# A change to a kernel

A Trainium2 kernel in raw Bass. Each change is traced through the code before it is run; then its result is given, and at the end why.

## The inputs

From the reference program:

~~~python
kernel_name = 'mk_adaln_ffn_d1_seqx_r2_033c92'
~~~

The reference program's inputs, by name, type and shape:

~~~text
x: float32 [32, 128, 2048]
condB_codebook: float32 [32]
L0_cond_weight: float32 [2048, 2048]
L0_cond_scale_log: float32 [2048, 16, 1]
L0_cond_lora_A: float32 [64, 2048]
L0_cond_lora_B: float32 [2048, 64]
L0_ffn_W_base: float32 [2048, 2048]
L0_ffn_b_base: float32 [2048]
L0_ffn_A_w: float32 [16, 2048]
L0_ffn_B_w: float32 [2048, 16]
L0_ffn_router_w: float32 [8, 2048]
L0_ffn_cores: float32 [8, 16, 16]
~~~

## The kernel

This version passes the check below. Parts that the changes do not touch are left out, as marked.

~~~python
import numpy as np
from contextlib import ExitStack
import concourse.bass as bass
import concourse.mybir as mybir
F32 = mybir.dt.float32
F32R = mybir.dt.float32r
I32 = mybir.dt.int32
U8 = mybir.dt.uint8
ALU = mybir.AluOpType
ACT = mybir.ActivationFunctionType
AXX = mybir.AxisListType.X
D = 2048
H = D // 2
NB = 16
NQ = 2 * NB
NT = 32
NE = 8
NR = 16
XW = NE + NR
DX = D + XW
NC = 32
NJ = NC - 1
NP = 7
NV = NJ - NP
NA, MK = NP - 1, NV - 1
# ... lines 26 to 31 stand in the diff
NCH = 5
GROW = float(2.0 ** 100)
FULL = 255.0
NG = len(GROUP)
FIRST = tuple(sum(GROUP[:g]) for g in range(NG + 1))
GC_BEFORE = tuple(NCH * sum(n - 1 for n in GROUP[1:max(g, 1)]) for g in range(NG))
LAST = NG - 1
N0 = GROUP[0]
NMAX = max(GROUP)
NF, FINAL_WHOLE, FINAL_LEVELS = 5, 2, (2, 5, 6)
UNTIL_TOKENS, UNTIL_WEIGHTS = (16, 24, 32), (0, 18, 26, 32)
RAW = 2 * NMAX + 3
HIGH = 2 * NMAX
NM = 5
NS = NB * NCH
RING = 6
AHEAD = 3
ACT_CHUNKS, DVE_CHUNKS = (0, 1, 2), (3, 4)
PER_SLOT = tuple(len(range(p, NT, 3)) for p in range(3))
PER_RING = tuple(len(range(r, NS, RING)) for r in range(RING))
HOME = (2, 2, 0, 0, 1, 1)
GUEST = {4: 2, 5: 0}
GUEST_LAST = {2: 0, 3: 1, 10: 0, 11: 1}
RELEASED = (NS - 4, NS - 2, NS)
QUAD = ((1, 4), (5, 4), (9, 4), (13, 3))
# ... lines 57 to 60 left out
PAIRS = NT // 2
HX = DX // 2
SEG = ((832, HX), (624, 832), (416, 624), (208, 416), (0, 208))
# ... lines 64 to 66 left out
FACTOR = {1: ("A11", 0), 2: ("A12", 1), 3: ("S4", 2), 4: ("A22", 3), 5: ("S1", 4), 6: ("S2", 5), 7: ("S3", 6)}
TARGET = {1: (0, 0), 2: (0, 0), 3: (0, 1), 4: (1, 0), 5: (1, 1), 6: (0, 1), 7: (1, 1)}
ORDER = ((1, 2), (5, 2), (1, 1), (6, 2), (3, 2), (1, 0), (7, 2), (5, 1), (6, 1), (5, 0), (6, 0), (3, 1), (7, 1), (3, 0),
         (7, 0), (2, 2), (2, 1), (2, 0), (4, 2), (4, 1), (4, 0))
NPR = len(ORDER)
# ... lines 72 to 86 stand in the diff
    return next(g for g in range(NG) if FIRST[g] <= b < FIRST[g + 1])
def startup():
# ... lines 89 to 106 left out
class Background:
    def __init__(self):
# ... lines 109 to 115 stand in the diff
            yield ("effect", self.q)
            self.q, self.j = self.q + 1, 0
# ... lines 118 to 121 left out
    def levels(self, until, share, consumed):
        left = NV * (until - self.q) - self.j
        for _ in range(max(0, left - int(self.total * (1 - share)))):
            yield from self.level(consumed)
    def begin(self, until):
        self.total = NV * (until - self.q) - self.j
def weights_of(g, back):
    until = UNTIL_WEIGHTS[g]
# ... lines 130 to 141 left out
def tokens_of(g, back):
    until = UNTIL_TOKENS[g]
    back.begin(until)
    for t in range(NT):
        for c in range(NCH):
            yield ("chunk", g, t, c)
            if c == 2 and t + 2 < NT:
                yield ("x_split", g, t + 2)
# ... lines 150 to 155 stand in the diff
        yield ("copied", n, i)
        yield ("formed", n, i)
    if k == OPERANDS_AT[-1]:
        yield ("lowered", n)
# ... lines 160 to 165 stand in the diff
            yield ("small_factors", s - 8)
        if s in LOW_AT:
# ... lines 168 to 180 left out
        after = {4: (("peak", a),), 5: (("pair_high", p + 1), ("pair_sums", p + 1)), 6: (("weigh", a), ("peak", b)),
                 8: (("weigh", b),), 9: (("turn", a),), 11: (("mix", a),), 12: (("sharpen", a),),
                 13: (("sums_high", p + 1), ("pair_low", p + 1)), 14: (("turn", b),), 15: (("mix", b), ("second", p, 0)),
                 16: (("sharpen", b),), 17: (("second", p, 1), ("first_done", p)),
                 18: (("second", p, 2),), 19: (("second", p, 3),)}
# ... lines 186 to 191 left out
def walk():
    yield from startup()
    back = Background()
# ... lines 195 to 201 stand in the diff
    def __init__(self, nc, ctx):
        self.nc = nc
        self.top = -(-nc.sbuf_base // 32) * 32
        at_op = self.space(288)
        raw = [self.space(H * 4) for _ in range(RAW)]
        self.wr = [self.put(f"wr{r}", at, H) for r, at in enumerate(raw)]
        self.wl = [self.put(f"wl{r}", at, H, F32R) for r, at in enumerate(raw)]
        self.wh = [self.take(f"wh{r}", H, F32R) for r in range(HIGH)]
        at_wh = self.top - HIGH * H * 4
        self.lbh = self.put("lbh", at_wh, D, F32R)
        self.lb = self.put("lb", at_wh + 8192, D)
        self.lbl = self.put("lbl", at_wh + 8192, D, F32R)
        self.ds = [self.put(f"ds{k}", at_wh + 16384 + 4096 * k, H) for k in range(NDS)]
# ... lines 215 to 222 stand in the diff
        at_v = self.top + NMAX * 512
        self.xh = [self.take(f"xh{p}", NMAX * 128, F32R) for p in range(3)]
        self.vh = self.put("vh", at_v, H, F32R)
        at_p = [self.space(DX * 4) for _ in range(3)]
        self.part = [self.put(f"part{p}", at, DX) for p, at in enumerate(at_p)]
# ... lines 228 to 242 left out
        self.pp = self.take("pp", H)
        self.tm = [self.take("tm0", H), self.put("tm1", at_v, H)]
        self.mk = [self.take(f"mk{k}", H, U8) for k in range(NM)]
        self.mp = [self.take(f"mp{k}", H, U8) for k in range(2)]
# ... lines 247 to 254 left out
        self.th = self.take("th", NJ)
        self.bj = self.take("bj", NJ)
        self.dj = self.take("dj", NJ)
        self.d0 = self.take("d0", 1)
# ... lines 259 to 264 stand in the diff
        both = [[self.put(f"op{kp}{k}", ops[kp][k], DX, F32R) for k in range(7)] for kp in range(2)]
        self.oh = [[t[:, 0:HX] for t in ts] for ts in both]
        self.ol = [[t[:, HX:DX] for t in ts] for ts in both]
# ... lines 268 to 288 left out
        def bank(name, n=1):
            return ctx.enter_context(nc.psum_tensor(name, [128, n * 512], F32))[:]
        self.acc = bank("acc", 2)
        self.pd = bank("pd")
# ... lines 293 to 298 stand in the diff
        if s in GUEST:
            p = GUEST[s]
            return self.xw[p], self.xl[p], self.xh[p]
        return self.kw[s % RING], self.kl[s % RING], self.kh[s % RING]
    def put(self, name, at, n, dtype=F32, rows=128):
        return self.nc.alloc_sbuf_tensor_at(name, [rows, n], dtype, offset=at)[:]
    def space(self, size):
        at = self.top
        self.top += -(-size // 32) * 32
        return at
    def take(self, name, n, dtype=F32):
        return self.put(name, self.space(n * (1 if dtype is U8 else 4)), n, dtype)
def grouped(t, a):
    return t.rearrange("p (a i) -> p a i", a=a)
def quarter(t, i, j):
    return t[:, 512 * i:512 * (i + 1)].rearrange("p (a j i) -> p a j i", a=2, j=2)[:, :, j, :]
def per_group(t, g0, n):
    return t[:, g0:g0 + n].unsqueeze(2).to_broadcast([128, n, 128])
def width(c):
    return CUT[c + 1] - CUT[c]
def cols(c):
    return slice(CUT[c], CUT[c + 1])
# ... lines 321 to 327 left out
def halves(t):
    return t.rearrange("p (h i) -> p h i", h=2)
def read_before(i):
    same = [j for j in range(NPR) if ORDER[j][1] == ORDER[i][1] and (ORDER[j][0] in (2, 3, 5)) == (ORDER[i][0] in (2, 3, 5))]
    return same[same.index(i) - 1] - (NPR if i == same[0] else 0)
def added_before(i):
    same = [j for j in range(i) if ORDER[j][1] == ORDER[i][1] and TARGET[ORDER[j][0]] == TARGET[ORDER[i][0]]]
# ... lines 335 to 341 left out
def slot_round(g, t):
    return 16 * (g * PER_SLOT[t % 3] + t // 3 + 1)
# ... lines 344 to 346 left out
def wait_consumed(e, S, q):
# ... lines 348 to 352 left out
    else:
        e.wait_ge(S["used"], NS * g)
def wait_final_row(e, S, k):
    if k in (0, 1, 4):
        r = FINAL_ROW + min(k, 2)
# ... lines 358 to 370 stand in the diff
    late += [(q, j) for q in range(2 * N0, NQ) for j in range(5, NV, 3)]
    return dict(zip(late, range(NDELTA)))
DELTA_AT = delta_places()
LAST_DELTA = max(DELTA_AT)
def lora_columns(Q):
    first = 128 * (Q == 0)
# ... lines 377 to 432 left out
    cb, cn, th, dj, sm, u = R.cb, R.cn, R.th, R.dj, R.sm, R.u
# ... lines 434 to 468 left out
def sync_program(e, R, S, io, part, delta, out):
    def raw(q):
# ... lines 471 to 476 stand in the diff
        e.wait_ge(S["lal"], Q)
        if Q == 1:
            e.wait_ge(S["pd"], NARROW)
        e.dma_start(R.la[:, 0:128 * n], io["la"][:, 128 * first:128 * (first + n)]).then_inc(S["la"], 16)
    def delta_out(n):
        ot, p = n % 16, n // 2 % NDS
        first, many = QUAD[n // 16]
# ... lines 484 to 496 left out
        at = r % NB if r < FINAL_ROW + 2 else FINAL_ROW % NB + 4
        e.dma_start(R.rows[r % 3], io["wb"][at]).then_inc(S[f"r{r % 3}"], 16)
    def final_row(k):
        if k >= NF:
            e.wait_ge(S["row"], FINAL_ROW + k - NF + 1)
        e.dma_start(R.fr[k % NF], io["wb"][FINAL_ROW % NB + k]).then_inc(S[f"f{k}"], 16)
    def weight(g, s):
        r, c, t, w = s % RING, s // NB, s % NB, slot_width(g, s)
        if s >= RING:
# ... lines 506 to 516 stand in the diff
        if g == LAST:
            first = 2 * (HX - SEG[c % NCH][1])
            e.dma_start(R.ring(s, True)[0][:, 0:w], io["ws"][t][:, first:first + w]).then_inc(S[f"k{r}"], 16)
# ... lines 520 to 531 stand in the diff
        else:
# ... lines 533 to 540 stand in the diff
            e.wait_ge(S["bw0"], 1)
        if n < 3:
            e.dma_start(R.bw[32 * n:32 * n + NR, :], io["bw"]).then_inc(S["bw"], 16)
        elif n < 5:
            k = 64 * (n - 3) + NR
            e.dma_start(R.bw[k:k + 1, :], io["b"]).then_inc(S["bb"], 16)
        else:
            k = 32 * (n - 5)
            if n == 5:
                e.wait_ge(S["cr0"], 1)
# ... lines 551 to 557 stand in the diff
            e.wait_ge(S["ps"], NPR * (p - 1))
        a, n = FIRST[LAST] * 128, 512
        for k in range(2):
            e.dma_start(R.px[p % 2][:, n * k:n * (k + 1)], io["x"][2 * p + k][:, a:a + n]).then_inc(S[f"xs{p % 2}"], 16)
# ... lines 562 to 595 left out
    e.dma_start(R.idn, io["id"]).then_inc(S["id"], 16)
# ... lines 597 to 599 left out
        row(r)
    for ev in walk():
# ... lines 602 to 608 stand in the diff
                if n % 2:
                    delta_out(n)
# ... lines 611 to 649 left out
        elif what == "chunk":
            g, t, c = at
# ... lines 652 to 667 stand in the diff
            p = at[0]
            if p + 1 < PAIRS:
# ... lines 670 to 680 left out
def tensor_program(e, R, S):
# ... lines 682 to 694 left out
        at, ot = unit_at(n), slice(n % 16 * 128, (n % 16 + 1) * 128)
        first, last = lora_columns(n // 16)
# ... lines 697 to 728 left out
    def final(k):
        b = N0 - 1
        at, kh = slice(k * 128, (k + 1) * 128), R.rh[k % 3]
        for c in range(NCH):
# ... lines 733 to 750 left out
            if k == NB // 2 - 1:
                if own(b, c):
                    done = one(bank, b, c)
                done.then_inc(S["g0"], 1)
        if k < NB // 2 - 1:
            done.then_inc(S["row"], 1)
# ... lines 757 to 763 stand in the diff
            b, v = FIRST[g] + i, c * n + i
            q = 2 * b + h
            bank = R.m[v % NCH]
# ... lines 767 to 779 left out
            if i == n - 1:
                done.then_inc(S["used"], 1)
            elif t == NB - 1:
                done.then_inc(S["gc"], 1)
    def last_slot(s):
        kp, at, t = s // NS, s // NB, s % NB
# ... lines 786 to 791 stand in the diff
            b, v = FIRST[LAST] + 2 * kp + i, 2 * at + i
            q, o = 2 * b + h, b * 128 - HX
            bank = R.m[v % NCH]
# ... lines 795 to 806 left out
            done = e.matmul(bank[:, 0:2 * w], low, kh, start=False, stop=t == NB - 1 and not one)
            if one:
                done = e.matmul(bank[:, w + c0 - a:w + c1 - a], R.idn, R.idn[:, c0 - o:c1 - o], start=False, stop=True)
        done.then_inc(S["used"], 1)
    def product(g, t, c, stop):
# ... lines 812 to 818 stand in the diff
            done = e.matmul(R.m[c][:, 0:w], xl, gh, start=False, stop=stop and k == n - 1)
        return done
    def ready(g, t, c):
        if t == 0:
            n = GROUP[g]
            if g == 0:
# ... lines 825 to 830 stand in the diff
            at = 256 * (int(name[1]) - 1) + 128 * kp
            return R.pxh[s][:, 768 + at:768 + at + 128], R.psl[s][:, at:at + 128]
        low = 512 + 256 * kp + 128 if name == "A22" else at
# ... lines 834 to 845 left out
        bank = chain[r][:, 0:c1 - c0]
# ... lines 847 to 857 left out
        for kp in range(2):
# ... lines 859 to 906 left out
    for ev in walk():
        what, at = ev[0], ev[1:]
# ... lines 909 to 915 left out
        elif what == "slot":
            if at[0] == LAST:
                last_slot(at[1])
            else:
# ... lines 920 to 925 stand in the diff
            second(*at)
# ... lines 927 to 930 left out
def scalar_program(e, R, S):
# ... lines 932 to 946 left out
        at, p, ot, many = unit_at(n), n // 2 % NDS, n % 2 * 128, QUAD[n // 16][1]
# ... lines 948 to 953 left out
    def unit(q, j):
# ... lines 955 to 959 left out
        else:
            if m >= NM:
                e.wait_ge(S["ac"], summed((m - NM) // MK, (m - NM) % MK + 1))
            e.activation(R.mk[m % NM], w, ACT.Identity, bias=R.bj[:, j:j + 1], scale=GROW).then_inc(S["mk"], 1)
        if j in mask_places(q):
            i = mask_places(q).index(j)
            k = NP * q + i
# ... lines 967 to 972 stand in the diff
            e.wait_ge(S["pd"], UNITS)
            e.wait_ge(S["lal"], len(QUAD))
            for p in range(NDS):
# ... lines 976 to 981 stand in the diff
        e.wait_ge(S["we"], 2 * N0)
        e.activation(R.vh[:, at], R.wr[raw_of(2 * N0 - 1)][:, at], ACT.Copy).then_inc(S["vh"], 1)
# ... lines 984 to 988 left out
    def weight(g, s):
        r, w = s % RING, slot_width(g, s)
        e.wait_ge(S[f"k{r}"], k_landed(g, s))
        kw, _, kh = R.ring(s, g == LAST)
        e.activation(kh[:, 0:w], kw[:, 0:w], ACT.Copy).then_inc(S["gh"], 1)
# ... lines 994 to 997 left out
    def chunk_out(g, c):
        n = GROUP[g]
        for i in range(n):
# ... lines 1001 to 1003 left out
            else:
                e.wait_ge(S["used"], NS * (g - 1) + NB * (c + 1))
# ... lines 1006 to 1013 stand in the diff
        e.wait_ge(S["mc"], NCH * t + c + 1)
        e.activation(R.part[t % 3][:, cols(c)], R.m[c][:, 0:width(c)], ACT.Copy).then_inc(S["ea"], 1)
    def low_weights(k):
        at = slice(512 * k, 512 * (k + 1))
# ... lines 1018 to 1024 left out
        kp, (a, z) = n // NCH, SEG[n % NCH]
# ... lines 1026 to 1070 left out
    for ev in walk():
        what, at = ev[0], ev[1:]
# ... lines 1073 to 1103 left out
        elif what == "chunk":
            g, t, c = at
            if g == 0 and (c - 1) in ACT_CHUNKS:
                evacuate(t, c - 1)
# ... lines 1108 to 1113 stand in the diff
            copied(*at)
        elif what == "pair_high":
# ... lines 1116 to 1124 left out
def vector_program(e, R, S):
    def lora_a(Q):
        (c0, c1), lo = lora_columns(Q), slice(64, 128)
# ... lines 1128 to 1145 left out
    for _ in book:
# ... lines 1147 to 1189 left out
        q, at = 2 * N0 - 1, slice(FINAL_WHOLE * 128, H)
# ... lines 1191 to 1196 left out
    def low_part(k, c, bank, count):
        e.wait_ge(S["hi"], count)
        e.tensor_tensor(R.gl[k][:, cols(c)], bank[:, 0:width(c)], R.gh[k][:, cols(c)].bitcast(F32),
                        ALU.subtract).then_inc(S["lo"], 1)
    def evacuate(g, t, c):
        p = R.part[t % 3][:, cols(c)]
        if g == 0 and c in DVE_CHUNKS:
            if t >= 3 and c == DVE_CHUNKS[0]:
# ... lines 1205 to 1215 stand in the diff
        kw, kl, kh = R.ring(s, g == LAST)
        e.tensor_tensor(kl[:, 0:w], kw[:, 0:w], kh[:, 0:w].bitcast(F32),
                        ALU.subtract).then_inc(S["gl"], 1)
    def formed(n, i):
        kp, (c0, c1) = n // NCH, SEG[n % NCH]
# ... lines 1221 to 1224 left out
            e.tensor_tensor(R.ol[kp][k][:, c0:c1], bank, R.oh[kp][k][:, c0:c1].bitcast(F32), ALU.subtract).then_inc(S["ol"], 1)
# ... lines 1226 to 1249 left out
        before = added_before(i)
        if before is not None:
            e.wait_ge(S["rd"], NPR * p + before + 1)
        at = R.pq[k][:, c0:c1]
# ... lines 1254 to 1256 left out
        at = R.pq[pair_part(t)][:, second_cols(u)]
# ... lines 1258 to 1288 left out
    for ev in walk():
        what, at = ev[0], ev[1:]
# ... lines 1291 to 1315 left out
        elif what == "chunk":
# ... lines 1317 to 1319 left out
            elif t:
                evacuate(g, t - 1, NCH - 1)
# ... lines 1322 to 1332 stand in the diff
        elif what == "slot":
            g, s = at
# ... lines 1335 to 1352 left out
def gpsimd_program(e, R, S):
    def normalise(q):
        w, d = R.wr[raw_of(q)], R.dl[q % 2]
        e.wait_ge(S[f"w{raw_of(q)}"], 16 * (q // RAW + 1))
        if q == 1:
            e.wait_ge(S["dl"], NARROW)
        else:
            e.wait_ge(S[f"dq{q % 2}"], 16 * (q // 2))
        e.tensor_tensor(w, w, d, ALU.add).then_inc(S["wg"], 1)
        e.wait_ge(S["wg"], q + 1)
        e.wait_ge(S["es"], SCALE_FIRST if q < 2 else SCALE_READY)
        e.tensor_tensor(grouped(w, 8), grouped(w, 8), per_group(R.rs, 8 * q, 8), ALU.mult).then_inc(S["n"], 1)
# ... lines 1365 to 1367 left out
        e.tensor_scalar(R.pp, R.mp[NP * q % 2], R.dj[:, NV:NV + 1], R.cn[:, 0:1], ALU.mult, ALU.add).then_inc(S["tm"], 1)
    def spare_scaled(q, i):
        k = NP * q + i
        e.wait_ge(S["mp"], k + 1)
        if k == 0:
            e.wait_ge(S["bk"], BOOK_READY)
        if q >= 2 * N0:
            e.wait_ge(S["pp"], NA * q + i - 1)
        elif i in (2, 3):
            e.wait_ge(S["pp"], NA * q + 1)
        elif i > 3:
            e.wait_ge(S["pp"], NA * q + i - 2)
        elif q:
            e.wait_ge(S["pp"], NA * q + i - 1)
        e.tensor_scalar(R.tm[scaled_level(q, i)], R.mp[k % 2], R.dj[:, NV + i:NV + i + 1], 0.0 if i else R.cn[:, 0:1],
                        ALU.mult, ALU.add).then_inc(S["tm"], 1)
    def spare_added(q, i):
# ... lines 1385 to 1393 left out
        first = R.tm[scaled_level(q, 0)] if i == 1 and q < 2 * N0 else R.pp
        e.tensor_tensor(R.pp, first, R.tm[scaled_level(q, i)], ALU.add).then_inc(S["pp"], 1)
    def effective(q):
        w = R.wr[raw_of(q)]
        e.wait_ge(S["cl"], q + 1)
        e.tensor_tensor(grouped(w, 8), grouped(w, 8), per_group(R.sc, 8 * q, 8), ALU.mult).then_inc(S["ws"], 1)
# ... lines 1400 to 1413 stand in the diff
            e.wait_ge(S["th"], 4 * n + i + 1)
            e.tensor_tensor(R.ol[kp][k][:, c0:c1], R.tt[:, 208 * i:208 * i + c1 - c0], R.oh[kp][k][:, c0:c1].bitcast(F32),
                            ALU.subtract).then_inc(S["tl"], 1)
    def pair_sums(p):
        s = p % 2
        a11, a12, a21, a22 = (quarter(R.px[s], k // 2, k % 2) for k in range(4))
        s1, s2, s3, s4 = (grouped(R.ps[s][:, 256 * k:256 * (k + 1)], 2) for k in range(4))
# ... lines 1421 to 1429 left out
        x, xl, xh = R.px[s], R.pxl[s], R.pxh[s]
# ... lines 1431 to 1447 left out
        at = slice(h * H, (h + 1) * H)
# ... lines 1449 to 1453 left out
    for ev in walk():
        what, at = ev[0], ev[1:]
        if what == "unit":
            q, j = at
            if j in SPARE_AT:
# ... lines 1459 to 1465 stand in the diff
                elif i == 0:
# ... lines 1467 to 1472 left out
                else:
# ... lines 1474 to 1480 stand in the diff
        elif what == "effect":
# ... lines 1482 to 1488 left out
        elif what == "split":
            split(*at)
# ... lines 1491 to 1498 stand in the diff
            pair_sums(*at)
        elif what == "pair_low":
            pair_low(*at)
def build(nc, io, out):
    part = nc.dram_tensor("part", [NT, 128, DX], F32, kind="Internal").ap()
    delta = nc.dram_tensor("delta", [NB, 128, D], F32, kind="Internal").ap()
    with ExitStack() as ctx:
        R = Room(nc, ctx)
        S = {name: ctx.enter_context(nc.semaphore(f"s_{name}")) for name in COMPUTE}
# ... lines 1508 to 1548 left out
    io = {k: nc.dram_tensor(f"in_{k}", a.shape, F32, kind="ExternalInput").ap() for k, a in arrays.items()}
# ... lines 1550 to 1553 left out
~~~

## The check

Each version is built for the chip and then run in the instruction-level simulator with its race detector on. The run must end, and the outputs must be finite and agree with the reference within bounds. A version can fail by a data race, a semaphore race, a deadlock, NaN or inf, wrong values, a read of memory that it has not written, or a refusal by the build. The simulator fills memory that was never written with NaN and refuses most reads of bytes that still belong to an earlier tile. The race detector takes semaphore waits and drains, with what follows from them, as order. Queue order serves between TensorE's matmuls and transposes, except in the row-tile case below; on another engine it does not order a compute instruction's write after an earlier compute instruction's read, whatever the distance. It also counts as data races, when nothing orders them, two engines on one PSUM bank and 32-partition quadrant, reads included; two matmuls from different row tiles of one tiling mode into one bank and quadrant; and two Pool instructions in which different Q7 cores both read or both write the same 16 partitions, the cores being counted from each operand's start partition. A wait on an engine's compute instruction covers its earlier compute instructions. Most reads of SBUF or PSUM bytes last written under another tensor's name are refused, padding included.

## Change 1, to the kernel above

~~~diff
--- before.py
+++ after.py
@@ -26,6 +26,7 @@
 SPARE_AT = (0, 3, 6, 10, 13, 16, 19)
 FIRST_AT, EARLY_AT = (1, 3, 5, 8, 11, 14, 17), (0, 1, 3, 6, 10, 13, 16)
 NORM_AT, SPLIT_EVERY = 8, 6
+ON_SCALAR = tuple(range(18, 24)) + tuple(range(26, 32))
 GROUP = (4, 4, 4, 4)
 FINAL_ROW = NB * GROUP[0] - NB // 2
 CUT = (0, 384, 768, 1152, 1664, DX)
@@ -72,15 +73,28 @@
 OPERANDS_AT = (1, 2, 3, 4, 5)
 LOW_AT, PAIR_AT = (40, 43, 56, 59), (104, 121)
 SECOND = (506, 4)
+SW = 448
+REST = (HX - SW) // 3 * 2
+MIX = (("prod", 1), ("prod", 2), ("rest", 0, 0), ("prod", 6), ("rest", 0, 1), ("prod", 5), ("rest", 0, 2), ("prod", 7),
+       ("prod", 3), ("rest", 1, 0), ("prod", 4), ("rest", 1, 1), ("rest", 1, 2))
+MIXED = (1, 2)
+MIX_FIRST, MIX_LAST = 1, PAIRS - 2
+NMIX = MIX_LAST - MIX_FIRST + 1
+SUM_SLOT = {4: 0, 6: 1, 5: 2, 3: 3}
+SPARE_RAW = {1: (3, 4, 2), 2: (0, 1, 10)}
+SPLITS = {1: tuple(range(8, 16)), 2: (16, 18, 20, 22, 17, 19, 21, 23), 3: (24, 26, 25, 27, 28, 29, 30, 31)}
+SPLIT_POS = {q: 8 * (g - 1) + k for g, qs in SPLITS.items() for k, q in enumerate(qs)}
+LATE_SPLITS = {20: 28, 24: 29, 28: 30, 32: 31}
 COMPUTE = (
     "es", "bk", "lbh", "lbl", "lah", "lal", "pd", "dl", "wg", "n", "mk", "mp", "ac", "tm", "pp", "cl", "ws", "we", "wh", "wl",
     "row", "fs", "fa", "vh", "vl", "rh", "rl", "g0", "hi", "lo", "used", "gc", "gh", "gl", "xh", "xl", "mc", "ea", "ed",
     "bw0", "bshi", "bs", "cr0", "s1", "s0",     "mx", "nm", "ex", "sm", "rc", "pr", "z", "pz", "zt", "pm", "mh", "ml",
+    "br", "bh", "bl", "qs", "qh", "ql",
     "oh", "ol", "xe", "tt", "th", "tl", "ys", "yh", "yl", "ps", "rd", "lw", "lr",
 )
 LOADS = (
     "sl", "lb0", "lb1", "lb2", "la0", "cb", "id", "la", "ds0", "ds1", "ds2", "dq0", "dq1", *(f"w{r}" for r in range(RAW)), "r0", "r1", "r2", "f2", "f3", "f5", "f6", "f7",
-    *(f"k{r}" for r in range(RING)), "x0", "x1", "x2", "pi0", "pi1", "pi2", "po0", "po1", "po2",
+    *(f"k{r}" for r in range(RING)), "x0", "x1", "x2", "x3", "pi0", "pi1", "pi2", "po0", "po1", "po2",
     *(f"pj{k}" for k in range(5)), *(f"ou{k}" for k in range(5)), "xs0", "xs1", "bw", "bb", "cr",
 )
 def group_of(b):
@@ -109,7 +123,7 @@
         self.q, self.j, self.split = 2 * N0, 1 + len(FINAL_LEVELS), 2 * N0
     def level(self, consumed):
         yield ("unit", self.q, self.j)
-        if self.j % SPLIT_EVERY == SPLIT_EVERY - 1 and (self.q, self.j) > LAST_DELTA:
+        if self.j % SPLIT_EVERY == SPLIT_EVERY - 1 and (self.q, self.j) > LAST_DELTA and self.split < 2 * FIRST[2]:
             yield from self.splits(min(self.q, self.split + 1), consumed)
         self.j += 1
         if self.j == NV:
@@ -150,6 +164,48 @@
             yield from back.levels(until, min(1.0, (NCH * t + c + 1) / (NT * NCH - 7)), 2 * FIRST[g + 1])
     yield from back.splits(2 * FIRST[g + 2], 2 * FIRST[g + 1])
     yield ("close", g)
+def mixed_tokens_of(g, back):
+    until = UNTIL_TOKENS[g]
+    back.begin(until)
+    costs = [unit_columns(u) for u in UNITS_OF[g]]
+    total, passed = sum(costs) - 7 * NCH * width(0), 0
+    for k, u in enumerate(UNITS_OF[g]):
+        p, at = u[0], k - PAIR_FIRST[g][u[0]]
+        yield ("mul", g, k)
+        if at == 0:
+            yield ("fetch", g, p)
+        if p == 0 and at in (0, 1, 2):
+            yield ("spread", g, at)
+        if p == 0 and at in (1, 2, 3, 4):
+            yield ("spread_high", g, at - 1)
+            yield ("spread_low", g, at - 1)
+        if p + 1 < PAIRS:
+            if at == 3:
+                yield ("x_split", g, 2 * p + 2)
+            if at == 4:
+                yield ("x_split", g, 2 * p + 3)
+                yield ("more", g, p)
+            if at == 5 and mixed(p + 1):
+                yield ("token_sums", g, p + 1)
+            if at == 6:
+                yield ("x_low", g, 2 * p + 2)
+            if at == 7:
+                yield ("x_low", g, 2 * p + 3)
+            if at == 9 and mixed(p + 1):
+                yield ("token_sums_high", g, p + 1)
+                yield ("token_sums_low", g, p + 1)
+        elif at < 8:
+            if g + 1 < LAST or at < 4:
+                yield ("split", SPLITS[g + 1][at])
+        if at == (9 if mixed(p) else 5):
+            yield ("half_done", g, p)
+        if p == PAIRS - 1 and at == 6:
+            yield ("next_weights", g)
+        if p == PAIRS - 1 and at == 8:
+            yield ("next_rounded", g)
+        passed += costs[k]
+        yield from back.levels(until, min(1.0, passed / total), 0)
+    yield ("close", g)
 def operand_steps(n, k):
     if k in OPERANDS_AT:
         i = OPERANDS_AT.index(k)
@@ -160,6 +216,10 @@
 def last_weights():
     for s in range(NSL):
         yield ("slot", LAST, s)
+        if s == 4:
+            yield ("cleared",)
+        if s in LATE_SPLITS:
+            yield ("split", LATE_SPLITS[s])
         if s >= NB:
             yield from operand_steps(s // NB - 1, s % NB)
         if 8 <= s < 16:
@@ -195,7 +255,9 @@
     for g in range(NG):
         if g:
             yield from weights_of(g, back)
-        if g < LAST:
+        if g in MIXED:
+            yield from mixed_tokens_of(g, back)
+        elif g < LAST:
             yield from tokens_of(g, back)
     yield from last_tokens()
 class Room:
@@ -215,8 +277,8 @@
         self.la = self.put("la", at_wh + 28672, 640)
         at_g = [self.top + k * 4 * DX for k in (N0 - 1, NMAX + N0 - 1)]
         at_first = self.top
-        self.gh = [self.take(f"gh{k}", DX, F32R) for k in range(NMAX)]
-        self.gl = [self.take(f"gl{k}", DX, F32R) for k in range(NMAX)]
+        self.gah, self.gal = self.take("gh", NMAX * DX, F32R), self.take("gl", NMAX * DX, F32R)
+        self.gh, self.gl = ([t[:, DX * k:DX * (k + 1)] for k in range(NMAX)] for t in (self.gah, self.gal))
         at_x = [self.space(NMAX * 512) for _ in range(3)]
         self.xw = [self.put(f"xw{p}", at, NMAX * 128) for p, at in enumerate(at_x)]
         self.xl = [self.put(f"xl{p}", at, NMAX * 128, F32R) for p, at in enumerate(at_x)]
@@ -259,6 +321,17 @@
         self.sm = self.take("sm", 2)
         assert self.top <= nc.sbuf_usable_end
         self.tmp = self.put("tmp", at_x[0], 1536)
+        self.sum_raw = [self.put(f"tr{k}", at_wh + 3584 * k, 2 * SW) for k in range(4)]
+        self.sum_h = [self.put(f"th{k}", at_wh + 3584 * k, 2 * SW, F32R) for k in range(4)]
+        self.sum_f = [self.put(f"tf{k}", at_wh + 14336 + 3584 * k, 2 * SW) for k in range(4)]
+        self.sum_l = [self.put(f"tl{k}", at_wh + 14336 + 3584 * k, 2 * SW, F32R) for k in range(4)]
+        self.sf = self.put("sf", at_wh + 28672, 1024)
+        self.fourth, self.sh, self.sl = {}, {}, {}
+        for g, (x, h, l) in SPARE_RAW.items():
+            self.fourth[g] = (self.put(f"xw3{g}", raw[x], 512), self.put(f"xl3{g}", raw[x], 512, F32R),
+                              self.put(f"xh3{g}", raw[x] + 2048, 512, F32R))
+            self.sh[g] = self.put(f"sh{g}", raw[h], 1024, F32R)
+            self.sl[g] = self.put(f"sl{g}", raw[l], 1024, F32R)
         row, r0 = 4 * DX, raw[0]
         ops = [[at_first + k * row for k in range(7)],
                [at_first + 7 * row, at_dl, at_op, at_op + row, at_op + 2 * row, r0 + 44864, r0 + 44864 + row]]
@@ -293,6 +366,9 @@
         self.m = [bank(f"m{c}") for c in range(NCH)]
         self.pz, self.pm, self.second = self.acc[:, 0:128], self.acc[:, 128:256], (self.acc[:, 512:1024], self.acc[:, 0:512])
         self.chain_a, self.chain_b = (self.m[2], self.m[1], self.pd), (self.m[4], self.m[3], self.m[0])
+    def token(self, g, t):
+        k = x_buffer(g, t)
+        return self.fourth[g] if k == 3 else (self.xw[k], self.xl[k], self.xh[k])
     def ring(self, s, last=False):
         if last and s in GUEST_LAST:
             return self.guest[GUEST_LAST[s]]
@@ -358,13 +434,82 @@
         e.wait_ge(S[f"r{r % 3}"], 16 * (r // 3 + 1))
     else:
         e.wait_ge(S[f"f{k}"], 16)
+def mixed(p):
+    return MIX_FIRST <= p <= MIX_LAST
+def units_of_stage():
+    units = []
+    for p in range(PAIRS):
+        if mixed(p):
+            units += [(p, *u) for u in MIX]
+        else:
+            units += [(p, "chunk", u, c) for u in range(2) for c in range(NCH)]
+    return units
+def unit_columns(u):
+    if u[1] == "prod":
+        return 6 * SW
+    return 12 * (REST if u[1] == "rest" else width(u[3]))
+def unit_bank(u):
+    if u[1] == "chunk":
+        return u[3]
+    if u[1] == "prod":
+        return 1 if u[2] in (2, 3, 5) else 0
+    return 2 + (6 * u[0] + 3 * u[2] + u[3]) % 4
+def unit_tokens(u):
+    if u[1] == "prod":
+        return (TARGET[u[2]][0],), {1: (0,), 2: (0,), 4: (1,)}.get(u[2], ())
+    return (u[2],), (u[2],)
+UNITS_OF = {g: units_of_stage() for g in MIXED}
+PAIR_FIRST = {g: {p: min(k for k, u in enumerate(UNITS_OF[g]) if u[0] == p) for p in range(PAIRS)} for g in MIXED}
+MC_BASE, ED_BASE = [0, NCH * NT], [0, len(DVE_CHUNKS) * NT]
+for _g in MIXED:
+    MC_BASE.append(MC_BASE[-1] + len(UNITS_OF[_g]))
+    ED_BASE.append(ED_BASE[-1] + len(UNITS_OF[_g]))
+def last_unit(g, t, reads):
+    return max(k for k, u in enumerate(UNITS_OF[g]) if u[0] == t // 2 and t % 2 in unit_tokens(u)[reads])
+def first_unit(g, t, reads):
+    return min(k for k, u in enumerate(UNITS_OF[g]) if u[0] == t // 2 and t % 2 in unit_tokens(u)[reads])
+def prod_unit(g, p, n):
+    return PAIR_FIRST[g][p] + MIX.index(("prod", n))
+def multiplied(g, k):
+    return MC_BASE[g] + k + 1
+def added(g, k):
+    return ED_BASE[g] + k + 1
+def bank_before(g, k):
+    return max((j for j in range(k) if unit_bank(UNITS_OF[g][j]) == unit_bank(UNITS_OF[g][k])), default=None)
+def target_before(g, k):
+    p, kind, *at = UNITS_OF[g][k]
+    same = [j for j in range(PAIR_FIRST[g][p], k) if UNITS_OF[g][j][1] == "prod" and TARGET[UNITS_OF[g][j][2]] == TARGET[at[0]]]
+    return max(same, default=None)
+def sums_count(g, p):
+    return NMIX * (g - 1) + p - MIX_FIRST + 1
+def sums_free(g):
+    return multiplied(g, prod_unit(g, MIX_LAST, 3))
+def x_buffer(g, t):
+    return t % 4 if g in MIXED else t % 3
+def x_landed(g, t):
+    if g == 0:
+        return 16 * (t // 3 + 1)
+    k = t % 4
+    return 16 * ((PER_SLOT[k] if k < 3 else 0) + NT // 4 * (g - 1) + t // 4 + 1)
+def x_released(g, k):
+    if g == 0:
+        return NCH * (3 * (PER_SLOT[k] - 1) + k + 1)
+    return multiplied(g, last_unit(g, NT - 4 + k, 1))
+def rest_columns(t, i):
+    if i < 2:
+        return t[:, HX * i + SW:HX * i + SW + REST]
+    return halves(t)[:, :, SW + REST:HX]
+def rest_bank(bank, i):
+    return bank[:, 0:REST] if i < 2 else halves(bank[:, 0:REST])
+def both_blocks(t, i, h):
+    return t.rearrange("p (a i n) -> p a i n", a=2, i=2)[:, :, i, HX * h:HX * h + SW]
 def wait_evacuated(e, S, g, t, c):
-    if g == 0 and c in ACT_CHUNKS:
+    if g in MIXED:
+        e.wait_ge(S["ed"], added(g, PAIR_FIRST[g][t // 2] + NCH * (t % 2) + c))
+    elif c in ACT_CHUNKS:
         e.wait_ge(S["ea"], len(ACT_CHUNKS) * t + ACT_CHUNKS.index(c) + 1)
-    elif g == 0:
+    else:
         e.wait_ge(S["ed"], len(DVE_CHUNKS) * t + DVE_CHUNKS.index(c) + 1)
-    else:
-        e.wait_ge(S["ed"], len(DVE_CHUNKS) * NT + NCH * NT * (g - 1) + NCH * t + c + 1)
 def delta_places():
     late = [(0, j) for j in range(6, 22, 2)] + [(1, j) for j in range(1, 7)] + [(2, 3), (2, 4)]
     late += [(q, j) for q in range(3, 2 * N0) for j in range(3, 7)]
@@ -471,6 +616,8 @@
         b, h = q // 2, q % 2
         if q >= RAW:
             wait_consumed(e, S, q - RAW)
+        if q == 2 * FIRST[LAST]:
+            e.wait_ge(S["mc"], sums_free(1))
         e.dma_start(R.wr[raw_of(q)], io["w"][b][:, h * H:(h + 1) * H]).then_inc(S[f"w{raw_of(q)}"], 16)
     def lora(Q):
         first, n = QUAD[Q]
@@ -506,11 +653,11 @@
             e.wait_ge(S["used"], NS * (g - 1) + s - RING + 1)
         if g == LAST and s in GUEST_LAST:
             if s == 2:
-                e.wait_ge(S["used"], NS * (LAST - 1))
+                e.wait_ge(S["mc"], sums_free(2))
             elif s == 3:
                 e.wait_ge(S["we"], NQ)
         elif s in GUEST:
-            e.wait_ge(S["mc"], NCH * (NT * (g - 1) + 3 * PER_SLOT[GUEST[s]] + GUEST[s] - 2))
+            e.wait_ge(S["mc"], x_released(g - 1, GUEST[s]))
         elif s < RING or first_at_home(g, s):
             p = HOME[r]
             e.wait_ge(S[f"po{p}"], 16 * g * PER_SLOT[p])
@@ -520,12 +667,17 @@
         else:
             e.dma_start(R.ring(s, g == LAST)[0][:, 0:w], io["wb"][t][:, cols(c)]).then_inc(S[f"k{r}"], 16)
     def load_x(g, t):
-        if t >= 3:
-            e.wait_ge(S["mc"], NCH * (NT * g + t - 2))
+        k = x_buffer(g, t)
+        if g == 0 and t >= 3:
+            e.wait_ge(S["mc"], NCH * (t - 2))
+        elif g and t >= 4:
+            e.wait_ge(S["mc"], multiplied(g, last_unit(g, t - 4, 1)))
         elif g:
-            e.wait_ge(S["mc"], NCH * NT * g)
+            e.wait_ge(S["mc"], MC_BASE[g])
+            if k == 3:
+                e.wait_ge(S["used"], NS * g)
         a, n = FIRST[g] * 128, GROUP[g] * 128
-        e.dma_start(R.xw[t % 3][:, 0:n], io["x"][t][:, a:a + n]).then_inc(S[f"x{t % 3}"], 16)
+        e.dma_start(R.token(g, t)[0][:, 0:n], io["x"][t][:, a:a + n]).then_inc(S[f"x{k}"], 16)
     def load_part(g, t):
         if t < 3:
             e.wait_ge(S["used"], NS * (g - 1) + RELEASED[t])
@@ -533,8 +685,11 @@
             e.wait_ge(S[f"po{t % 3}"], slot_round(g, t - 3))
         e.dma_start(R.part[t % 3], part[t]).then_inc(S[f"pi{t % 3}"], 16)
     def store_part(g, t):
-        for c in range(NCH):
-            wait_evacuated(e, S, g, t, c)
+        if g == 0:
+            for c in range(NCH):
+                wait_evacuated(e, S, g, t, c)
+        else:
+            e.wait_ge(S["ed"], added(g, last_unit(g, t, 0)))
         e.dma_start(part[t], R.part[t % 3]).then_inc(S[f"po{t % 3}"], 16)
     def small_factors(n):
         if n == 0:
@@ -551,7 +706,7 @@
             e.dma_start(R.cr[:, k:k + NR], io["cores"]).then_inc(S["cr"], 16)
     def load_pair(p):
         if p == 0:
-            e.wait_ge(S["mc"], NCH * NT * LAST)
+            e.wait_ge(S["mc"], MC_BASE[LAST])
         elif p == 1:
             e.wait_ge(S["used"], NS * (LAST - 1) + NSL)
         else:
@@ -602,7 +757,7 @@
         what, at = ev[0], ev[1:]
         if what == "unit":
             q, j = at
-            if j == 0 and 2 * N0 < q + 1 < NQ:
+            if j == 0 and 2 * N0 < q + 1 < NQ and q + 1 != 2 * FIRST[LAST]:
                 raw(q + 1)
             if at in DELTA_AT:
                 n = DELTA_AT[at]
@@ -652,16 +807,35 @@
             if c == 0:
                 if t + 2 < NT:
                     load_x(g, t + 2)
-                if g and 2 <= t < NT - 1:
-                    load_part(g, t + 1)
                 if t:
                     store_part(g, t - 1)
             if t == NT - 1 and c == 1:
                 for s in range(RING):
                     weight(g + 1, s)
+        elif what == "fetch":
+            g, p = at
+            if p + 1 < PAIRS:
+                load_x(g, 2 * p + 2)
+                load_x(g, 2 * p + 3)
+            if p:
+                store_part(g, 2 * p - 1)
+        elif what == "more":
+            g, p = at
+            if p:
+                load_part(g, 2 * p + 2)
+        elif what == "half_done":
+            g, p = at
+            store_part(g, 2 * p)
+            if p + 1 < PAIRS:
+                load_part(g, 2 * p + 3)
+        elif what == "next_weights":
+            for s in range(RING):
+                weight(at[0] + 1, s)
         elif what == "close":
             if at[0] + 1 < LAST:
                 store_part(at[0], NT - 1)
+            if at[0] == 1:
+                raw(2 * FIRST[LAST])
         elif what == "small_factors":
             small_factors(*at)
         elif what == "pair":
@@ -757,7 +931,9 @@
     def slot(g, s):
         c, t, n = s // NB, s % NB, GROUP[g]
         if s == 0:
-            e.wait_ge(S["wl"], 2 * FIRST[g + 1] - 2 * N0)
+            e.wait_ge(S["wl"], 8 * g if g == 1 else 8 * g - 4)
+        if s == 8:
+            e.wait_ge(S["wl"], 8 * g)
         e.wait_ge(S["gl"], NS * (g - 1) + s + 1)
         h, w = t // 8, width(c)
         for i in range(n):
@@ -786,6 +962,8 @@
         a, z = SEG[at % NCH]
         h, w = t // 8, z - a
         if s == 0:
+            e.wait_ge(S["wl"], NQ - 2 * N0 - 4)
+        if s == NS:
             e.wait_ge(S["wl"], NQ - 2 * N0)
         e.wait_ge(S["gl"], NS * (LAST - 1) + s + 1)
         for i in range(2):
@@ -812,7 +990,7 @@
         n, w = GROUP[g], width(c)
         for k in range(n):
             at = slice(k * 128, (k + 1) * 128)
-            xh, xl = R.xh[t % 3][:, at], R.xl[t % 3][:, at]
+            _, xl, xh = (x[:, at] for x in R.token(g, t))
             gh, gl = R.gh[k][:, cols(c)], R.gl[k][:, cols(c)]
             e.matmul(R.m[c][:, 0:w], xh, gh, start=k == 0, stop=False)
             e.matmul(R.m[c][:, 0:w], xh, gl, start=False, stop=False)
@@ -825,6 +1003,59 @@
                 e.wait_ge(S["lo"], NCH * (n - 1) + c + 1)
             else:
                 e.wait_ge(S["lo"], NCH * FIRST[g] + max(NCH * (n - 1) + c, c * n + n - 1) + 1)
+    def sum_operand(n, kp, low):
+        g_ = R.gl if low else R.gh
+        if n in (1, 2, 3):
+            k, h = ((0, 0), (1, 0), (1, 1))[n - 1]
+            return g_[2 * kp + k][:, HX * h:HX * h + SW]
+        return (R.sum_l if low else R.sum_h)[SUM_SLOT[FACTOR[n][1]]][:, SW * kp:SW * (kp + 1)]
+    def sum_factor(g, p, n, kp):
+        name = FACTOR[n][0]
+        if name[0] == "A":
+            t, at = 2 * p + int(name[1]) - 1, 256 * kp + 128 * (int(name[2]) - 1)
+            _, xl, xh = R.token(g, t)
+            return xh[:, at:at + 128], xl[:, at:at + 128]
+        at = 256 * (int(name[1]) - 1) + 128 * kp
+        return R.sh[g][:, at:at + 128], R.sl[g][:, at:at + 128]
+    def mul(g, k):
+        p, kind, *at = UNITS_OF[g][k]
+        if kind == "chunk":
+            t, c = 2 * p + at[0], at[1]
+            if c == 0:
+                e.wait_ge(S["xl"], NT * g + t + 1)
+            ready(g, t, c)
+        elif k == PAIR_FIRST[g][p]:
+            e.wait_ge(S["xl"], NT * g + 2 * p + 1)
+        elif (kind, *at) == ("rest", 1, 0):
+            e.wait_ge(S["xl"], NT * g + 2 * p + 2)
+        if (kind, *at) == ("prod", 6):
+            e.wait_ge(S["ql"], sums_count(g, p))
+            e.wait_ge(S["bl"], 4 * g)
+        before = bank_before(g, k)
+        if before is not None:
+            e.wait_ge(S["ed"], added(g, before))
+        if kind == "chunk":
+            product(g, t, c, True).then_inc(S["mc"], 1)
+            return
+        bank = (*R.m, R.pd)[unit_bank(UNITS_OF[g][k])]
+        if kind == "prod":
+            n = at[0]
+            for kp in range(2):
+                high, low = sum_factor(g, p, n, kp)
+                oh, ol = sum_operand(n, kp, False), sum_operand(n, kp, True)
+                e.matmul(bank[:, 0:SW], high, oh, start=kp == 0 and n in (1, 2, 5), stop=False, skip_group_check=n in (3, 4, 6, 7))
+                e.matmul(bank[:, 0:SW], high, ol, start=False, stop=False, skip_group_check=n in (3, 4, 6, 7))
+                done = e.matmul(bank[:, 0:SW], low, oh, start=False, stop=kp == 1, skip_group_check=n in (3, 4, 6, 7))
+        else:
+            u, i = at
+            _, xl, xh = R.token(g, 2 * p + u)
+            for b in range(GROUP[g]):
+                r = slice(b * 128, (b + 1) * 128)
+                gh, gl = rest_columns(R.gh[b], i), rest_columns(R.gl[b], i)
+                e.matmul(rest_bank(bank, i), xh[:, r], gh, start=b == 0, stop=False)
+                e.matmul(rest_bank(bank, i), xh[:, r], gl, start=False, stop=False)
+                done = e.matmul(rest_bank(bank, i), xl[:, r], gh, start=False, stop=b == GROUP[g] - 1)
+        done.then_inc(S["mc"], 1)
     def factor(name, kp, s):
         at = {"A11": 256 * kp, "A12": 256 * kp + 128, "A22": 512 + 128 * kp}.get(name)
         if at is None:
@@ -920,6 +1151,8 @@
                 slot(*at)
         elif what == "chunk":
             chunk(*at)
+        elif what == "mul":
+            mul(*at)
         elif what == "prod":
             prod(*at)
         elif what == "second":
@@ -967,6 +1200,12 @@
             if k >= 2:
                 e.wait_ge(S["tm"], k - 1)
             e.activation(R.mp[k % 2], w, ACT.Identity, bias=R.bj[:, NV + i:NV + i + 1], scale=GROW).then_inc(S["mp"], 1)
+            if q in ON_SCALAR and i:
+                e.wait_ge(S["mp"], k + 1)
+                e.wait_ge(S["tm"], k)
+                e.wait_ge(S["pp"], NA * q + i - 1)
+                e.activation(R.tm[0], R.mp[k % 2], ACT.Identity, bias=0.0,
+                             scale=R.dj[:, NV + i:NV + i + 1]).then_inc(S["tm"], 1)
     def split(q):
         e.wait_ge(S["we"], q + 1)
         if q == 2 * N0:
@@ -976,6 +1215,7 @@
                 e.wait_ge(S[f"ds{p}"], 16 * len(range(p, NDELTA // 2, NDS)))
         if q - HIGH >= 2 * N0:
             wait_consumed(e, S, q - HIGH)
+            e.wait_ge(S["mc"], multiplied(q // 8 - 1, prod_unit(q // 8 - 1, MIX_LAST, 4)))
         e.activation(R.wh[high_of(q)], R.wr[raw_of(q)], ACT.Copy).then_inc(S["wh"], 1)
     def final_weights():
         at = slice(FINAL_WHOLE * 128, H)
@@ -1006,8 +1246,19 @@
             e.activation(R.gh[i][:, cols(c)], R.m[v % NCH][:, 0:width(c)], ACT.Copy).then_inc(S["hi"], 1)
     def split_x(g, t):
         n = GROUP[g] * 128
-        e.wait_ge(S[f"x{t % 3}"], slot_round(g, t))
-        e.activation(R.xh[t % 3][:, 0:n], R.xw[t % 3][:, 0:n], ACT.Copy).then_inc(S["xh"], 1)
+        e.wait_ge(S[f"x{x_buffer(g, t)}"], x_landed(g, t))
+        xw, _, xh = R.token(g, t)
+        e.activation(xh[:, 0:n], xw[:, 0:n], ACT.Copy).then_inc(S["xh"], 1)
+    def spread_high(g, k):
+        e.wait_ge(S["br"], 8 * (g - 1) + (3, 5, 6, 8)[k])
+        e.activation(R.sum_h[k], R.sum_f[k], ACT.Copy).then_inc(S["bh"], 1)
+    def token_sums_high(g, p):
+        e.wait_ge(S["qs"], 4 * sums_count(g, p))
+        if p > MIX_FIRST:
+            e.wait_ge(S["mc"], multiplied(g, prod_unit(g, p - 1, 3)))
+        elif g > 1:
+            e.wait_ge(S["used"], NS * g)
+        e.activation(R.sh[g], R.sf, ACT.Copy).then_inc(S["qh"], 1)
     def evacuate(t, c):
         if t >= 3 and c == ACT_CHUNKS[0]:
             e.wait_ge(S[f"po{t % 3}"], slot_round(0, t - 3))
@@ -1108,6 +1359,13 @@
             if t == NT - 1 and c == 3:
                 weight(g + 1, 0)
                 weight(g + 1, 1)
+        elif what == "next_rounded":
+            weight(at[0] + 1, 0)
+            weight(at[0] + 1, 1)
+        elif what == "spread_high":
+            spread_high(*at)
+        elif what == "token_sums_high":
+            token_sums_high(*at)
         elif what == "close":
             weight(at[0] + 1, 2)
         elif what == "copied":
@@ -1205,11 +1463,46 @@
                 e.wait_ge(S[f"po{t % 3}"], slot_round(0, t - 3))
             e.wait_ge(S["mc"], NCH * t + c + 1)
             e.tensor_copy(p, R.m[c][:, 0:width(c)]).then_inc(S["ed"], 1)
-        elif g:
-            if c == 0:
-                e.wait_ge(S[f"pi{t % 3}"], slot_round(g - 1, t))
-            e.wait_ge(S["mc"], NCH * (NT * g + t) + c + 1)
-            e.tensor_tensor(p, R.m[c][:, 0:width(c)], p, ALU.add).then_inc(S["ed"], 1)
+    def mul_added(g, k):
+        p, kind, *at = UNITS_OF[g][k]
+        t = 2 * p + unit_tokens(UNITS_OF[g][k])[0][0]
+        part, bank = R.part[t % 3], (*R.m, R.pd)[unit_bank(UNITS_OF[g][k])]
+        if k == first_unit(g, t, 0):
+            e.wait_ge(S[f"pi{t % 3}"], slot_round(g - 1, t))
+        e.wait_ge(S["mc"], multiplied(g, k))
+        if kind == "chunk":
+            c = at[1]
+            to, of = part[:, cols(c)], bank[:, 0:width(c)]
+        elif kind == "rest":
+            to, of = rest_columns(part, at[1]), rest_bank(bank, at[1])
+        else:
+            first = HX * TARGET[at[0]][1]
+            to, of = part[:, first:first + SW], bank[:, 0:SW]
+            before = target_before(g, k)
+            if before is not None:
+                e.wait_ge(S["ed"], added(g, before))
+        e.tensor_tensor(to, of, to, ALU.add).then_inc(S["ed"], 1)
+    def spread(g, k):
+        br, r, f, n = S["br"], R.sum_raw, R.sum_f, 8 * (g - 1)
+        def rebuilt(to, i, h):
+            e.tensor_tensor(grouped(r[to], 2), both_blocks(R.gah, i, h).bitcast(F32), both_blocks(R.gal, i, h).bitcast(F32),
+                            ALU.add).then_inc(br, 1)
+        if k == 0:
+            e.wait_ge(S["used"], NS * g)
+            e.wait_ge(S["lo"], NCH * FIRST[g + 1])
+            rebuilt(1, 0, 1)
+            rebuilt(0, 0, 0)
+            e.wait_ge(br, n + 2)
+            e.tensor_tensor(f[0], r[1], r[0], ALU.subtract).then_inc(br, 1)
+        elif k == 1:
+            rebuilt(2, 1, 1)
+            e.wait_ge(br, n + 4)
+            e.tensor_tensor(f[1], r[2], r[1], ALU.subtract).then_inc(br, 1)
+            e.tensor_tensor(f[2], r[2], f[0], ALU.subtract).then_inc(br, 1)
+        else:
+            rebuilt(3, 1, 0)
+            e.wait_ge(br, n + 7)
+            e.tensor_tensor(f[3], r[3], f[2], ALU.subtract).then_inc(br, 1)
     def weight(g, s):
         w = slot_width(g, s)
         e.wait_ge(S["gh"], NS * (g - 1) + s + 1)
@@ -1322,11 +1615,23 @@
             if t == NT - 1 and c == 3:
                 weight(g + 1, 0)
                 weight(g + 1, 1)
+        elif what == "mul":
+            if at[1]:
+                mul_added(at[0], at[1] - 1)
+        elif what == "spread":
+            spread(*at)
+        elif what == "next_rounded":
+            weight(at[0] + 1, 0)
+            weight(at[0] + 1, 1)
         elif what == "close":
-            evacuate(at[0], NT - 1, NCH - 1)
+            if at[0]:
+                mul_added(at[0], len(UNITS_OF[at[0]]) - 1)
+            else:
+                evacuate(0, NT - 1, NCH - 1)
             weight(at[0] + 1, 2)
-        elif what == "split" and at[0] == NQ - 1:
+        elif what == "cleared":
             wait_consumed(e, S, RAW * (NQ // RAW) + 1)
+            e.wait_ge(S["mc"], MC_BASE[LAST])
             e.memset(R.bw, 0.0).then_inc(S["bw0"], 1)
             e.wait_ge(S["pd"], UNITS)
             e.memset(R.cr, 0.0).then_inc(S["cr0"], 1)
@@ -1400,14 +1705,39 @@
         e.wait_ge(S["ws"], q + 1)
         e.tensor_tensor(w, w, R.dl[q % 2], ALU.add).then_inc(S["we"], 1)
     def split(q):
-        e.wait_ge(S["wh"], q - 2 * N0 + 1)
+        e.wait_ge(S["wh"], SPLIT_POS[q] + 1)
         e.tensor_tensor(R.wl[raw_of(q)], R.wr[raw_of(q)], R.wh[high_of(q)].bitcast(F32),
                         ALU.subtract).then_inc(S["wl"], 1)
     def split_x(g, t):
-        n = GROUP[g] * 128
+        n, (xw, xl, xh) = GROUP[g] * 128, R.token(g, t)
         e.wait_ge(S["xh"], NT * g + t + 1)
-        e.tensor_tensor(R.xl[t % 3][:, 0:n], R.xw[t % 3][:, 0:n], R.xh[t % 3][:, 0:n].bitcast(F32),
-                        ALU.subtract).then_inc(S["xl"], 1)
+        if mixed(t // 2):
+            e.wait_ge(S["qs"], 4 * sums_count(g, t // 2))
+        e.tensor_tensor(xl[:, 0:n], xw[:, 0:n], xh[:, 0:n].bitcast(F32), ALU.subtract).then_inc(S["xl"], 1)
+    def spread_low(g, k):
+        e.wait_ge(S["bh"], 4 * (g - 1) + k + 1)
+        if k in (0, 2):
+            e.wait_ge(S["br"], 8 * (g - 1) + (6 if k == 0 else 8))
+        e.tensor_tensor(R.sum_l[k], R.sum_f[k], R.sum_h[k].bitcast(F32), ALU.subtract).then_inc(S["bl"], 1)
+    def token_sums(g, p):
+        n, x = 4 * (sums_count(g, p) - 1), [R.token(g, t)[0] for t in (2 * p, 2 * p + 1)]
+        a11, a12, a21, a22 = (quarter(x[k // 2], 0, k % 2) for k in range(4))
+        s1, s2, s3, s4 = (grouped(R.sf[:, 256 * k:256 * (k + 1)], 2) for k in range(4))
+        for t in (2 * p, 2 * p + 1):
+            e.wait_ge(S[f"x{x_buffer(g, t)}"], x_landed(g, t))
+        if n:
+            e.wait_ge(S["ql"], n // 4)
+        if p == MIX_FIRST:
+            e.wait_ge(S["used"], NS * g)
+        e.tensor_tensor(s1, a21, a22, ALU.add).then_inc(S["qs"], 1)
+        e.tensor_tensor(s3, a11, a21, ALU.subtract).then_inc(S["qs"], 1)
+        e.wait_ge(S["qs"], n + 1)
+        e.tensor_tensor(s2, s1, a11, ALU.subtract).then_inc(S["qs"], 1)
+        e.wait_ge(S["qs"], n + 3)
+        e.tensor_tensor(s4, a12, s2, ALU.subtract).then_inc(S["qs"], 1)
+    def token_sums_low(g, p):
+        e.wait_ge(S["qh"], sums_count(g, p))
+        e.tensor_tensor(R.sl[g], R.sf, R.sh[g].bitcast(F32), ALU.subtract).then_inc(S["ql"], 1)
     def operands(n):
         kp, (c0, c1) = n // NCH, SEG[n % NCH]
         for i, k in enumerate((4, 6, 5, 3)):
@@ -1459,7 +1789,8 @@
                 i = SPARE_AT.index(j)
                 if q >= 2 * N0:
                     if i:
-                        spare_scaled(q, i)
+                        if q not in ON_SCALAR:
+                            spare_scaled(q, i)
                         spare_added(q, i)
                     elif q > 2 * N0:
                         spare_base(q)
@@ -1474,7 +1805,7 @@
                     if i + 1 < NP:
                         spare_scaled(q, i + 1)
                     spare_added(q, i)
-            if j == NORM_AT and q + 1 < NQ:
+            if j == NORM_AT and q + 1 < NQ and q + 1 != 2 * FIRST[LAST]:
                 normalise(q + 1)
             if at == (0, 11):
                 lora_b(1)
@@ -1491,8 +1822,17 @@
         elif what == "slot":
             if at == (LAST, 20):
                 clear()
-        elif what == "x_split" and at[0]:
+        elif what == "x_split" and at[0] and at[1] < 2 or what == "x_low":
             split_x(*at)
+        elif what == "spread_low":
+            spread_low(*at)
+        elif what == "token_sums":
+            token_sums(*at)
+        elif what == "token_sums_low":
+            token_sums_low(*at)
+        elif what == "close":
+            if at[0] == 1:
+                normalise(2 * FIRST[LAST])
         elif what == "lowered":
             operands(*at)
         elif what == "pair_sums":
~~~

### Trace

**Step 1. Hunks in order.**
- Constants: ON_SCALAR, SW=448, REST, MIX, SPARE_RAW, split orders; semaphores br, bh, bl, qs, qh, ql, x3.
- Background and walk: splits stop at q=16; stages 1 and 2 use `mixed_tokens_of`; `cleared` and LATE_SPLITS enter the last weights.
- Room: gh/gl become slices of gah/gal; sum buffers overlay wh; a fourth token buffer, sh and sl overlay raw slots.
- Helpers: unit banks, counts, landed and released values.
- Sync: raw(24) deferred; guest, x, part and store waits.
- Tensor: split wl waits and `mul`.
- Scalar: scaling on Activation, split wait, spread_high, token_sums_high.
- Vector: mul_added, spread, cleared.
- Pool: SPLIT_POS, sums, low parts, normalise(24) at close.

**Step 2. Geometry.** DX=2072 and HX=1036. The remainder is 588, so REST=392. Units i=0,1 cover 448..840 of each half; i=2 covers 840..1036 of both, 2×196=392. Every column is covered once, and 392 and 448 fit a 512-word bank. A gh row is 8288 bytes, a multiple of 32, so joining the four moves nothing. The overlay takes 14336+14336+4096=32768 bytes, exactly eight wh slots.

**Step 3. Is the product algebra right?** spread gives f0=B12−B11, f1=B22−B12, f2=B22−f0, f3=B21−f2. Pool gives s1=A21+A22, s3=A11−A21, s2=s1−A11, s4=A12−s2. SUM_SLOT maps products 5, 7, 6, 4 to f0, f1, f2, f3. Bank 0 holds P1, then P1+P6, then +P7, then +P4. Bank 1 holds P2, is restarted with P5, then takes +P3. Adds: (0,0)=P1+P2; (0,1)=(P1+P6)+(P5+P3); (1,1)=P5+(P1+P6+P7); (1,0)=P1+P6+P7+P4, where P4 carries the minus sign through f3. These are the Winograd forms. `start` is set for 1, 2 and 5 only. The Trainium skill's PSUM page says a later matmul without the first flag adds where bits are set; no other group opens in banks 0 or 1 between.

**Step 4. Bank reuse.** Each `mul` waits `added(g, before)` for the same bank. Pair 1 rest(0,0) takes 2+6%4=4, rest(0,1) takes 5, which is pd. pd has no earlier unit in the stage. Could delta work still be there? `split(8)` waits pd≥UNITS on Scalar, Tensor waits wl≥8, and wl follows wh. Deltas precede. Vector reads a bank only after mc, and the next matmul waits ed, so no collision shows. At stage start the chunk path keeps `ready`.

**Step 5. In-place sum buffers.** br counts: r1=1, r0=2, f0=3, r2=4, f1=5, f2=6, r3=7, f3=8. sum_h overwrites r at 3, 5, 6, 8: r0's reader is f0 (3), r1's last is f1 (5), r2's is f2 (6), r3's is f3 (8). sum_l[0] overwrites f0, still needed by f2; `6 if k == 0` covers it. sum_l[2] waits 8 for f3. Vector waits n+2, n+4, n+7 before dependent reads. The first write over wh follows used≥NS*g, and both gah and gal are complete at lo≥NCH*FIRST[g+1].

**Step 6. Token sums.** token_sums reads xw, while xl overwrites the same bytes; `split_x` waits qs≥4·count. The event order is at=5, then 6 and 7. sf is rewritten after ql of the previous pair, hence after qh and the Pool read. sh is rewritten after mc of product 3, index 8, the last S factor user; the event stands at 9. For g=1, p=1 sh has no used wait of its own, but qs follows Pool's used≥NS*g.

**Step 7. Overlaid raw slots.** With RAW=11, stage 1 units q=18..23 use raw 7,8,9,10,0,1. Spares 3,4,2 held 14,15,13, consumed by used≥NS. raw(24) goes to slot 2 after sums_free(1). raw(25) goes to slot 3, where token 31 lived: does it wait? Sync first passed `store_part(1,31)`, whose ed wait follows all stage 1 matmuls. Stage 2 units 26..31 use 4..9; spares 0,1,10 held 22,23,21, also consumed.

**Step 8. Splits.** In pair 15 of stage 1, split 23 comes at at=7. Remaining columns are 4608+6144+4896=15648; the total cost is 758016 and the discounted total 744576. int(144·2208/744576)=0, so effect(23) has already been emitted. Split 21 at at=6 leaves one level, all in q=23. wh overwrite waits product 4 of pair 14, index 10, the last product. Slots 0..7 use the h=0 halves 16,18,20,22, matching wl≥12; slot 8 waits 16. In the last stage kp=0 needs 24..27 (wl≥20), and slot NS waits 24. SPLIT_POS follows the same order.

**Step 9. x and part traffic.** x0 at g=1, t=0 is 16·12 after eleven stage 0 loads; x3 starts at 16. load_x(t) waits the last read of t−4 on the same buffer. Parts: 0..2 come from the weights stage, then half_done loads 3, `more` 4, half_done 5, through 30 and 31. load_part(4) waits the store of 1, issued at fetch 1. Product 5 is the first write of token 2p+1, and waits pi. target_before orders Vector's repeated adds.

**Step 10. Scaling on Scalar.** k=NP*q+i; it waits mp k+1, tm k and pp NA*q+i−1. tm increments from both engines are therefore serial: base by Pool, then Scalar, each after the former. The mask operand and [P,1] scale are legal for Activation. `scaled_level` and the wait in spare_added are left out.

**Step 11. Is there a cycle?** Scalar's pp wait needs Pool's earlier add; Pool's x_low, spread_low and sums_low need Scalar events that stand earlier in the walk. Sync at next_weights blocks on we≥32 for slot 3 of the last group. The remaining level and effect(31) need no later Sync work: raw(31) and the last part loads were issued. normalise(24) waits a DMA issued at the same close. No cycle appears.

**Step 12. Guest and clearing.** Guest slot 2 of the last group now waits sums_free(2), which frees sh and sl but not token 31's buffer in raw 0. The guest's address is left out, so this stays open. bw is cleared after MC_BASE[LAST], before small_factors at s−8. Whether new attributes such as R.sl replace an older one is also in omitted lines.

**Step 13. Weighing.** No printed line yields a fault. The riskiest new access is the wh overlay, closed at entry by used≥NS*g and at exit by `multiplied(..., prod_unit(..., MIX_LAST, 4))`. What remains open is the guest's address. The forecast is that the version passes; a data race around the overlaid raw slots would be the next guess.

Verdict before the run: it passes the check (chance of passing: 79 in 100).

### Result

The version passed the check. It also gave the right result on a Trainium2 chip.

## Why change 1 passed

A near version read memory that it had not written, or went out of bounds:

~~~text
RuntimeError: Attempt to read data for sbuf tensor tf0_163 (id: 120) accessed memory that's potentially conflicting with
  - tl0_167 (line 380, 
~~~

From that version to this one:

~~~diff
--- before.py
+++ after.py
@@ -1717,4 +1717,6 @@
     def spread_low(g, k):
         e.wait_ge(S["bh"], 4 * (g - 1) + k + 1)
+        if k in (0, 2):
+            e.wait_ge(S["br"], 8 * (g - 1) + (6 if k == 0 else 8))
         e.tensor_tensor(R.sum_l[k], R.sum_f[k], R.sum_h[k].bitcast(F32), ALU.subtract).then_inc(S["bl"], 1)
     def token_sums(g, p):
~~~

The change lays four sets of operand names over two sets of bytes: `tf{k}` and `tl{k}` share the offset `at_wh + 14336 + 3584 * k`. Pool's `spread_low` overwrites `sum_f[k]` in place as `sum_l[k]`. Its `bh` wait shows only that Scalar has copied `sum_f[k]`. Vector still needs two of these sums: `f[2]` is formed as `r[2]` minus `f[0]` (`br` 6 of each eight), and `f[3]` as `r[3]` minus `f[2]` (`br` 8). Scalar may copy `f[0]` once `br` reaches 3, so without another wait Pool may overwrite it before Vector reads it again. The line `e.wait_ge(S["br"], 8 * (g - 1) + (6 if k == 0 else 8))` holds Pool back for exactly those two slots. `f[1]` and `f[3]` have no later Vector reader.

The near version lacked that wait. Its message names a read of `tf0` that meets `tl0`; likely Vector's `f[2]` subtraction reading `f[0]` after Pool's write, since the message shows neither instruction. The rule comes from the check: most reads of bytes last written under another tensor's name are refused. The code supplies the overlap. On a chip the missing wait would also leave the read and the write unordered across engines, which the Trainium skill's architecture page calls a real hazard. That near version on a chip: not run.

The trace in hindsight. The forecast was right. Step 5 decided it: it counts `br` 1 to 8, finds that `sum_l[0]` overwrites `f0` while `f2` still needs it, and cites `6 if k == 0` as the cover, with 8 for `f3`. The final step instead named the whole wh overlay's entry and exit as riskiest; the near version broke inside it. The recount of widths, `br` values, raw slots, split timing and load counts agrees. Steps 10 and 12 rested partly on left-out lines: `scaled_level`, the waits in `spare_added`, and the guest's address. The pass shows that the check finds no conflict there, including the guest load against token 31's buffer.

To carry over. When a low part overwrites its source in place on another engine, list every later reader of the source, not only the copy that produced the high part, and match each to a wait before the overwrite.
